# A change to a kernel

A Trainium2 kernel in raw Bass for eight cores. Each change is traced through the code before it is run; then its result is given, and at the end why.

## The inputs

The reference program's inputs, by name, type and shape, before any split over the cores:

~~~text
L0_attn_hidden_states: float32 [1, 2048, 128]
L0_attn_Wq: float32 [128, 128]
L0_attn_bq: float32 [128]
L0_attn_Wk: float32 [128, 128]
L0_attn_bk: float32 [128]
L0_attn_Wv: float32 [128, 128]
L0_attn_bv: float32 [128]
L0_attn_Wo: float32 [128, 128]
L0_attn_bo: float32 [128]
L0_attn_rel_W: float32 [3, 256]
L0_attn_rel_b: float32 [3]
L0_attn_logical_bias: float32 [16, 3]
L0_attn_gate_W: float32 [16, 128]
L0_attn_gate_b: float32 [16]
L0_ffn_Wr1: float32 [128, 64]
L0_ffn_br1: float32 [64]
L0_ffn_ln_scale: float32 [64]
L0_ffn_ln_bias: float32 [64]
L0_ffn_Wr2: float32 [64, 8]
L0_ffn_br2: float32 [8]
L0_ffn_W1: float32 [8, 128, 1024]
L0_ffn_b1: float32 [8, 1024]
L0_ffn_W2: float32 [8, 512, 128]
L0_ffn_b2: float32 [8, 128]
~~~

## The kernel

This version passes the check below. Parts that the changes do not touch are left out, as marked.

~~~python
# ... lines 1 to 4 stand in the diff
F16 = mybir.dt.float16
I32 = mybir.dt.int32
ALU = mybir.AluOpType
ACT = mybir.ActivationFunctionType
AX_X = mybir.AxisListType.X
P = 128
NCORES = 8
S, D = 2048, 128
H, HD = 16, 8
T = S // P
OWN = S // NCORES
QT = OWN // P
NS = 512
FC = S // NS
CT = NS // P
GROUPS, SIDES, GH = 4, 2, 2
SIDE = P // SIDES
PIECE = GH * HD
LOW_QUERIES, SHIFT_ROW, LOW_KEYS = PIECE, 2 * PIECE, 3 * PIECE
SHIFT_UNIT = 32.0
UQ = P // GH
UNITS = OWN // UQ
STEPS = UNITS * T
# ... lines 28 to 35 stand in the diff
CAP = 2.0 ** 62
VG, VH = 4, 2
VP = H // VH
VW = VH * HD + 1
E, F = 8, 512
FT = F // P
# ... lines 42 to 45 left out
WSCALE = 64.0
# ... lines 47 to 59 left out
def build(nc, x, consts, w1, w2, out):
    a_dram = nc.dram_tensor("a_parts", [2, OWN, 4, H], F16, kind="Internal").ap()
    ctx = ExitStack()
    with ctx:
        def sb(name, shape, dt, c=ctx):
            return c.enter_context(nc.sbuf_tensor(name, shape, dt))
        def sem(name, c=ctx):
            return c.enter_context(nc.semaphore(name))
        psS = ctx.enter_context(nc.psum_tensor("psS", [P, 2, 2 * NS], F32))
        psO = ctx.enter_context(nc.psum_tensor("psO", [P, NS], F32))
        psM = ctx.enter_context(nc.psum_tensor("psM", [P, 2, NS], F32))
        psX = ctx.enter_context(nc.psum_tensor("psX", [P, NS], F32))
# ... lines 72 to 85 left out
def rough_root(nc, act, done, g, tiles, base=0):
# ... lines 87 to 91 left out
def newton_root(nc, dve, done, g, tiles, base=0):
# ... lines 93 to 126 left out
def layer(nc, sb, sem, g):
    C, xs, banks, cst = g["C"], g["xs"], g["banks"], g["cst"]
    psS, psO, psM, psX = g["psS"], g["psO"], g["psM"], g["psX"]
    stats, mv, rstd = g["stats"], g["mv"], g["rstd"]
    a_dram, w1, w2, out = g["a_dram"], g["w1"], g["w2"], g["out"]
    with ExitStack() as ctx:
# ... lines 133 to 135 left out
        kst = sb("kst", [P, GROUPS, S], F16, ctx)
        V = sb("V", [P, T, H // VH, VW], F32, ctx)
# ... lines 138 to 143 left out
        qb = sb("qb", [P, UNITS, GROUPS, GH, UQ], F16, ctx)
# ... lines 145 to 158 left out
        ast = sb("ast", [P, QT * BLOCKS, H], F16, ctx)
        diag = sb("diag", [P, IB], F16, ctx)
        acur = sb("acur", [P, QT, BLOCKS * H, IB], F16, ctx)
        ex = sb("ex", [P, QT, 2, 2, NS], F32, ctx)
        prob = sb("prob", [P, QT, HALVES, 2, CW], F32, ctx)
        pp = sb("pp", [P, 2, 4, CW], F16, ctx)
        pst = sb("pst", [P, 2, BLOCKS, CW], F16, ctx)
        pst2 = ex[:, :, :, :, :].rearrange("p t a e n -> p (t a e n)").bitcast(F16).rearrange("p (b k) -> p b k", b=BLOCKS)
# ... lines 167 to 173 stand in the diff
        den = sb("den", [P, VH, VG], F32, ctx)
        att = sb("att", [P, VP, HD], F32, ctx)
        attT = sb("attT", [VP * HD, GH, P], F32, ctx)
# ... lines 177 to 185 left out
        same = sb("same", [P, E, E], F32, ctx)
        chosen = sb("chosen", [P, QT, E], F32, ctx)
        row = sb("row", [P, QT], F32, ctx)
        apart = sb("apart", [P, QT, E], F32, ctx)
# ... lines 190 to 195 left out
        w1p = prob[:, :, :, :, :].rearrange("p t c r k -> p (t c r k)").bitcast(F16).rearrange(
            "p (e a n) -> p e a n", e=E, a=2)
        w2s = pst[:, 1].rearrange("p b k -> p (b k)").bitcast(F32).rearrange("p (e n d) -> p e n d", e=E, n=FT)
        w1raw = [xs[:, T - 2 * F // D:, :].rearrange("p t d -> p (t d)"), xT[:, S - 2 * F:]]
        names = ["first", "later", "bn", "rs", "xn", "tr", "xt", "kc", "kh", "kl", "units", "w_small", "w_q",
                 "w_nat", "w_rel", "q_ps", "qum", "qud", "qb", "nat_ps", "nat", "turn", "gexp", "gate", "gparts", "a_out", "a_in",
                 "v_ps", "v", "v_ones", "b_ps", "ex", "add0", "add1", "add_last", "sum0", "sum1", "ln", "prob", "hi", "lo",
                 "acur", "mxs", "mxused", "mrow", "zero_sh", "sh", "sh_ps", "shrow", "zero_o", "scores",
                 "exps", "av", "osb", "o_ps", "den", "att", "attb", "aT_ps", "aT", "y_ps", "bo", "y", "st",
                 "w1_in0", "w1_in1", "w2_in", "w_sc", "w_hi", "w_lo", "b1_sc", "xn2", "xt2_ps", "xt2", "x_hi", "x_lo", "h_ps",
                 "gelu_exp", "hT_ps", "hT", "l_ps", "sig", "wd", "wT_ps", "wT", "b2_ps", "b2_in", "x2ps", "x1ps", "gl", "hd",
                 "yps", "acc", "out"]
        s = {name: sem("a_" + name, ctx) for name in names}
        for c in range(FC):
            s[f"x{c}"] = sem(f"a_x{c}", ctx)
        for half in range(HALVES):
            s[f"k_in{half}"] = sem(f"a_k_in{half}", ctx)
            for w in range(P // UQ):
                s[f"st_in{half}{w}"] = sem(f"a_st_in{half}{w}", ctx)
        for t in range(QT):
# ... lines 216 to 223 stand in the diff
        OWN_QUERIES = (1, 2)
        NATURAL = 3
        BUSY_BANKS = (7, 3)
        ROUTE = (6, 7)
        X2_BANKS, X1_BANKS = (0, 2, 4), (1, 3, 5)
        SUM_BANK = 6
# ... lines 230 to 233 left out
        def cols(c):
            return slice(c * NS, (c + 1) * NS)
        def unit(n):
            return divmod(n, P // UQ)
        def relation_sums(t, c):
            half, at = divmod(c, FC // HALVES)
# ... lines 240 to 244 left out
        def half_of(t, c):
            return t * HALVES + c
        def parts_of(t, c):
            return pp[:, half_of(t, c) % 2].rearrange("p (r n) k -> p r n k", n=2)
        with nc.Block() as block:
            @block.sync
            def _(sp):
                xv = x_view(g["x"])
                for c in range(FC):
                    sp.dma_start(xs[:, CT * c:CT * (c + 1), :], xv[:, CT * c:CT * (c + 1), :]).then_inc(s[f"x{c}"], 16)
                sp.dma_start(cst[:, N_FIRST:], g["consts"][:, N_FIRST:]).then_inc(s["later"], 16)
                def stack_keys(half):
                    sp.wait_ge(s["kl"], 2 * (half + 1))
                    here = slice(half * CW, (half + 1) * CW)
                    for first, part in ((0, kh), (LOW_QUERIES, kh), (LOW_KEYS, kl)):
                        for v in range(SIDES):
                            sp.dma_start(kst[v * SIDE + first:v * SIDE + first + PIECE, :, here],
                                         part[v * SIDE:(v + 1) * SIDE, here]).then_inc(s[f"k_in{half}"], 16)
                def stack_probabilities(t, c):
                    k = half_of(t, c)
                    sp.wait_ge(s["hi"], 2 * (k + 1))
                    sp.wait_ge(s["lo"], 2 * (k + 1))
                    if (t, c) == (0, 1):
                        for half in range(HALVES):
                            sp.wait_ge(s[f"k_in{half}"], K_INS)
                    if (t, c) == (1, 0):
                        sp.wait_ge(s["sum0"], FC)
# ... lines 272 to 281 stand in the diff
                for z in range(2):
                    sp.dma_start(a_dram[z].rearrange("(t p) a h -> p t (a h)", p=P),
                                 gparts[:, z].rearrange("p t r n h -> p t (r n h)")).then_inc(s["a_out"], 16)
# ... lines 285 to 292 stand in the diff
                def load_w1(e):
                    if e == 0:
                        sp.wait_ge(s["xn"], T)
                    elif e == 1:
                        sp.wait_ge(s["kc"], FC)
                        sp.wait_ge(s["v_ps"], FC)
                        sp.wait_ge(s["b_ps"], 3 * FC)
                    else:
                        sp.wait_ge(s["w_lo"], e - 1)
                    sp.dma_start(w1raw[e % 2], w1[e, :, :]).then_inc(s[f"w1_in{e % 2}"], 16)
# ... lines 303 to 312 stand in the diff
                sp.wait_ge(s["out"], 16 * QT)
            @block.gpsimd
            def _(pool):
                nc.gpsimd.memset(ones[:, :], 1.0).then_inc(s["w_small"], 1)
                nc.gpsimd.memset(shpad[:, :, :], 0.0).then_inc(s["zero_sh"], 1)
                pool.wait_ge(s["zero_sh"], 1)
                nc.gpsimd.memset(kst[:, :, :], SHIFT_UNIT).then_inc(s["units"], 1)
                pool.wait_ge(s["units"], 1)
                pool.wait_ge(s["first"], 16)
# ... lines 322 to 343 left out
                pool.wait_ge(s["later"], 16)
                nc.gpsimd.tensor_copy(diag[:, :], C("diag")).then_inc(s["acur"], 1)
                def diagonal(n):
                    t, w = unit(n)
                    blocks = slice(n * UB, (n + 1) * UB)
                    rows = slice(w * UB * H, (w + 1) * UB * H)
                    nc.gpsimd.tensor_tensor(
# ... lines 351 to 353 left out
                        ALU.mult).then_inc(s["acur"], 1)
# ... lines 355 to 361 left out
                def lows(t, c, first=0, classes=2):
                    end = first + classes
                    pool.wait_ge(s["hi"], 2 * half_of(t, c) + end)
# ... lines 365 to 370 stand in the diff
                    nc.gpsimd.tensor_tensor(qb[:, n], mine.rearrange("p g (a i) -> p g a i", a=1).to_broadcast(full),
                                            zm[:, :].rearrange("p (a z b) -> p a z b", a=1, b=1).to_broadcast(full),
                                            ALU.mult).then_inc(s["qb"], 1)
                pool.wait_ge(s["qud"], GROUPS)
                queries(0)
                sums(1, 0)
                sums(1, 1)
# ... lines 378 to 384 stand in the diff
                for r in range(2):
                    lows(0, 1, r, 1)
# ... lines 387 to 389 left out
                for n in range(2, UNITS):
                    queries(n)
                    diagonal(n)
# ... lines 393 to 400 stand in the diff
                def split_w1(e):
                    raw = w1raw[e % 2]
# ... lines 403 to 408 left out
                pool.wait_ge(s["lo"], 2 * QT * HALVES)
# ... lines 410 to 414 left out
            def _(act):
                act.dma_start(cst[:, 0:N_FIRST], g["consts"][:, 0:N_FIRST]).then_inc(s["first"], 16)
# ... lines 417 to 419 left out
                def tokens(c):
                    act.wait_ge(s["tr"], c + 1)
                    nc.scalar.copy(xT[:, cols(c)], banks[TRANSPOSED[c % 2]]).then_inc(s["xt"], 1)
                def high_keys(c):
                    act.wait_ge(s["kc"], c + 1)
                    nc.scalar.activation(kh[:, cols(c)], banks[KEYS[c]], ACT.Identity, bias=C("bkC")).then_inc(s["kh"], 1)
                def high_queries():
                    act.wait_ge(s["w_q"], 4)
                    for gr in range(GROUPS):
                        act.wait_ge(s["q_ps"], gr // 2 * 2 + 2)
                        nc.scalar.activation(qum[:, gr, :], banks[OWN_QUERIES[gr // 2]][:, gr % 2 * OWN:(gr % 2 + 1) * OWN],
                                             ACT.Identity, bias=bqm[:, gr:gr + 1], scale=C("qmask")).then_inc(s["qum"], 1)
                def relation_exps(c, t):
                    act.wait_ge(s["turn"], 3)
                    if c >= 2:
                        act.wait_ge(s[f"sum{t}"], c - 1)
# ... lines 436 to 441 left out
                def logarithm(t, c, r):
                    act.wait_ge(s[f"sum{t}"], (c + 1) * FC // HALVES)
                    a = prob[:, t, c, r, :]
                    nc.scalar.activation(a, a, ACT.Ln, bias=1.0).then_inc(s["ln"], 1)
                def probability(t, c, r):
                    act.wait_ge(s["ln"], 2 * half_of(t, c) + r + 1)
                    a = prob[:, t, c, r, :]
                    nc.scalar.activation(a, a, ACT.Exp, scale=-1.0).then_inc(s["prob"], 1)
                def probabilities(t, c):
# ... lines 451 to 460 stand in the diff
                                   banks[VALUES[c % 2]].rearrange("p (t g n) -> p t g n", t=CT, g=H // VH)).then_inc(s["v"], 1)
                root(0)
# ... lines 463 to 476 left out
                relation_exps(0, 1)
                high_keys(3)
# ... lines 479 to 485 stand in the diff
                    relation_exps(2, t)
                values(2)
                relation_exps(3, 0)
# ... lines 489 to 494 stand in the diff
                    row = SIDE + SHIFT_ROW
                    nc.scalar.copy(qb[row:row + GH, n].rearrange("p g z i -> p (g z i)"),
                                   psX[row:row + GH, :]).then_inc(s["shrow"], 1)
                def exps(k):
                    act.wait_ge(s["scores"], k + 1)
# ... lines 500 to 502 left out
                def copy_outputs(n):
                    act.wait_ge(s["av"], T * (n + 1))
                    if n > 0:
                        act.wait_ge(s["o_ps"], n)
                    nc.scalar.copy(osb[:, :], psO[:, 0:VH * P]).then_inc(s["osb"], 1)
                def copy_transposed(n):
# ... lines 509 to 512 left out
                    nc.scalar.copy(attT[:, :, w * UQ:(w + 1) * UQ],
                                   psX[0:VP * HD, 2 * P:3 * P].rearrange("p (z i) -> p z i", z=GH)).then_inc(s["aT"], 1)
                def copy_tokens(t):
                    act.wait_ge(s["xt2_ps"], t + 1)
                    nc.scalar.copy(xT2[:, t, :], banks[ROUTE[t]][:, 0:P]).then_inc(s["xt2"], 1)
# ... lines 518 to 526 left out
                def copy_hidden(t):
                    act.wait_ge(s["hT_ps"], t + 1)
                    nc.scalar.copy(hT[:, t, :], banks[ROUTE[t]][0:R1, 2 * P:3 * P]).then_inc(s["hT"], 1)
                def sigmoid(t):
                    act.wait_ge(s[f"r{t}"], 10)
                    f, scale = ((ACT.Exp, -1.0), (ACT.Tanh, 0.5))[t]
                    nc.scalar.activation(apart[:, t, :], apart[:, t, :], f, scale=scale).then_inc(s["sig"], 1)
                def gelu(n):
                    t, e, ft, _ = hidden(n)
# ... lines 536 to 540 left out
                    nc.scalar.activation(G[:, n % PACE, :], banks[X2_BANKS[n % PACE]][:, 0:P], ACT.Gelu_apprx_tanh,
                                         bias=b1s[:, e, FT + ft:FT + ft + 1], scale=1.0 / WSCALE).then_inc(s["gl"], 1)
                shift_rows(0)
                pieces = [(step, 1, c, r) for c in range(HALVES) for step in (logarithm, probability) for r in range(2)]
                beside = dict(zip((2, 4, 6, 8, 10, 16, 18, 20), pieces))
                beside.update({ROUTE_AT["copy_tokens"]: (copy_tokens, 0), ROUTE_AT["router_gelu"]: (router_gelu, 0),
                               ROUTE_AT["copy_hidden"]: (copy_hidden, 0), ROUTE_AT["sigmoid"]: (sigmoid, 0)})
                for k in range(STEPS):
                    n, j = divmod(k, T)
# ... lines 550 to 556 stand in the diff
                        step(*which)
                    if j == ROWS_AT and n + 1 < UNITS:
                        shift_rows(n + 1)
                act.preload_act_table_set("gelu_apprx_tanh_and_others")
                copy_outputs(UNITS - 1)
                beside = {LAST_AT["copy_transposed"]: copy_transposed, LAST_AT["copy_tokens"]: copy_tokens,
# ... lines 563 to 569 left out
            def _(dve):
# ... lines 571 to 637 left out
                nc.vector.scalar_tensor_tensor(gtop[:, :, :], gate2, 1.0 / SHIFT_UNIT,
                                               dL[:, 2:3, H:].to_broadcast([P, UNITS, HPS]), ALU.mult, ALU.mult).then_inc(s["gate"], 1)
# ... lines 640 to 653 left out
                def cap_last():
                    dve.wait_ge(s["add_last"], FC // HALVES)
                    a = prob[:, 0, HALVES - 1, :, :]
# ... lines 657 to 680 stand in the diff
                        dve.wait_ge(s["sh_ps"], n)
                    for z in range(GH):
                        half = slice(z * UQ, (z + 1) * UQ)
                        nc.vector.scalar_tensor_tensor(
                            shpad[half, :, :].rearrange("p g (v r) -> p g v r", v=SIDES)[:, :, :, SHIFT_ROW + z],
                            mrow[half, :].rearrange("p (g v) -> p g v", v=SIDES), -1.0 / SHIFT_UNIT,
                            gtop[half, n, :].rearrange("p (g v) -> p g v", v=SIDES), ALU.mult,
                            ALU.subtract).then_inc(s["sh"], 1)
                def shift_rows(n):
                    dve.wait_ge(s["sh_ps"], n + 1)
                    dve.wait_ge(s["qb"], n + 1)
                    nc.vector.tensor_copy(qb[SHIFT_ROW:SHIFT_ROW + GH, n].rearrange("p g z i -> p (g z i)"),
                                          psX[SHIFT_ROW:SHIFT_ROW + GH, :]).then_inc(s["shrow"], 1)
# ... lines 694 to 778 left out
                def count(t):
# ... lines 780 to 782 left out
                    nc.vector.tensor_tensor(flat(same), flat(same), C("before"), ALU.mult).then_inc(done, 1)
# ... lines 784 to 839 left out
                    nc.vector.scalar_tensor_tensor(xs[:, t, :], banks[SUM_BANK][:, 0:P], down_wts[:, t, e:e + 1], xs[:, t, :],
                                                   ALU.mult, ALU.add).then_inc(s["acc"], 1)
# ... lines 842 to 875 stand in the diff
                        token_statistics(0)
                        token_root(0)
# ... lines 878 to 900 left out
                beside = {LAST_AT["residual"]: residual, LAST_AT["token_statistics"]: token_statistics,
# ... lines 902 to 918 left out
            def _(pe):
                pe.wait_ge(s["first"], 16)
                def tokens(c):
                    for t in range(CT * c, CT * (c + 1)):
# ... lines 923 to 925 left out
                        ins = nc.tensor.transpose(banks[TRANSPOSED[c % 2]][:, t % CT * P:(t % CT + 1) * P], xn[:, t, :], C("ident"))
# ... lines 927 to 930 left out
                def natural():
                    pe.wait_ge(s["w_nat"], 3)
                    for t in range(QT):
                        ins = nc.tensor.matmul(banks[NATURAL][:, t * (2 + H):(t + 1) * (2 + H)], xT[:, t * P:(t + 1) * P],
                                               wnat[:, 0:2 + H], start=True, stop=True)
                    for n in range(UNITS):
                        for z in range(GH):
                            ins = nc.tensor.matmul(banks[NATURAL][z * UQ:(z + 1) * UQ, P + n * HPS:P + (n + 1) * HPS],
                                                   xT[:, n * UQ:(n + 1) * UQ],
                                                   wnat[:, 2 + H + z * HPS:2 + H + (z + 1) * HPS], start=True, stop=True)
                    ins.then_inc(s["nat_ps"], 1)
# ... lines 942 to 946 left out
                def logits(c, r):
# ... lines 948 to 955 left out
                    nc.tensor.matmul(banks[row % 4], dJb[:, r, :], xT[:, cols(c)], start=True, stop=True).then_inc(s["b_ps"], 1)
                def values(c):
# ... lines 958 to 960 left out
                        pe.wait_ge(s["kl"], c + 3)
                    for t in range(CT):
# ... lines 963 to 1029 stand in the diff
                    if j == 0 and n > 0:
                        pe.wait_ge(s["osb"], n)
                    for a in range(VP // VG):
                        for r in range(VG):
                            at = a * VG + r
                            ins = nc.tensor.matmul(psO[32 * r:32 * r + VW, a * P:(a + 1) * P], V[:, j, at, :],
                                                   ET[:, k % 2, at * P:(at + 1) * P], start=j == 0 and a == 0,
                                                   stop=j == T - 1, skip_group_check=True)
# ... lines 1038 to 1045 stand in the diff
                def out_transpose(n):
                    pe.wait_ge(s["attb"], n + 1)
                    nc.tensor.transpose(psX[0:VP * HD, 2 * P:3 * P], att[:, :, :].rearrange("p h d -> p (h d)"),
                                        C("ident")).then_inc(s["aT_ps"], 1)
                def out_project(t):
                    pe.wait_ge(s["aT"], 2 * (t + 1))
                    wo = C("woT").rearrange("p (z d) -> p z d", z=GH)
                    for z in range(GH):
                        ins = nc.tensor.matmul(psX[:, 3 * P:], attT[:, z, :], wo[0:VP * HD, z, :], start=z == 0, stop=z == GH - 1)
                    ins.then_inc(s["y_ps"], 1)
                def transpose_tokens(t):
                    pe.wait_ge(s["xn2"], t + 1)
                    if t == 0:
                        pe.wait_ge(s["mxused"], MAXS * UNITS)
# ... lines 1060 to 1077 left out
                def up(n):
                    t, e, ft, _ = hidden(n)
# ... lines 1080 to 1087 left out
                    for half, done, used, bank in ((1, "x2ps", "gl", X2_BANKS[n % PACE]), (0, "x1ps", "hd", X1_BANKS[n % PACE])):
# ... lines 1089 to 1091 left out
                        for k, (wpart, xpart) in enumerate(((0, 0), (0, 1), (1, 0))):
                            ins = nc.tensor.matmul(banks[bank][:, 0:P], w1p[:, e, wpart, here], xp[:, xpart, t, :],
                                                   start=k == 0, stop=k == 2)
                        ins.then_inc(s[done], 1)
                def down(to, ft):
# ... lines 1097 to 1103 left out
                    ins = nc.tensor.matmul(banks[SUM_BANK][:, 0:P], hid[:, to % 2, ft, :], w2s[:, e, ft, :],
                                           start=ft == 0, stop=ft == FT - 1)
                    if ft == FT - 1:
                        ins.then_inc(s["yps"], 1)
# ... lines 1108 to 1118 left out
                keys(2)
                keys(3)
                for r in range(3):
# ... lines 1122 to 1152 stand in the diff
                pe.wait_ge(s["v_ones"], 1)
                pe.wait_ge(s["ex"], EXPS * FC)
                keep_busy(BUSY_BANKS[1], WARM[1])
# ... lines 1156 to 1184 stand in the diff
                    if k in beside:
                        beside[k](0)
                up(0)
                times_v(STEPS - 1)
                transpose_weights(0)
                up(1)
                weighted_b2(0)
                outputs(UNITS - 1)
                beside = {LAST_AT["out_transpose"]: out_transpose, LAST_AT["out_project"]: out_project,
# ... lines 1194 to 1204 left out
                for part in range(FT):
                    down(QT * E - 1, part)
def x_view(x):
    return x.rearrange("(t p) d -> p t d", p=P)
def max_of(m):
    c, rest = divmod(m, SIDES * GROUPS)
# ... lines 1211 to 1221 stand in the diff
LAST_AT = {"normalize": 1, "out_transpose": 4, "copy_transposed": 4, "out_project": 5, "residual": 5, "token_statistics": 6,
           "token_root": 7, "normalize_tokens": 13, "transpose_tokens": 15, "copy_tokens": 15, "low_tokens": 16,
           "router_hidden": 17, "router_statistics": 17, "router_variance": 18, "router_root": 19, "normalize_router": 25,
           "router_gelu": 27, "transpose_hidden": 29, "copy_hidden": 29, "router_logits": 31, "rank": 31, "count": 32,
           "choose": 33, "compare": 34, "sigmoid": 36, "weigh": 37, "transpose_weights": 40, "copy_weights": 40,
           "weighted_b2": 43, "add_b2": 43}
CAP_AT = 26
# ... lines 1229 to 1234 left out
def kernel(**inputs):
# ... lines 1236 to 1240 left out
    def put(name, a):
        packed[:, AT[name]] = a
# ... lines 1243 to 1267 left out
    put("zmask", np.tile(np.repeat(np.eye(GH, dtype=np.float32), HD, axis=0), (P // PIECE, 1)))
    put("gateb2", np.repeat(by_side(g["attn_gate_b"]).reshape(GH, HPS), UQ, axis=0))
    bias = g["attn_logical_bias"]
    sides = np.repeat(by_side(bias).reshape(GH, HPS, 3).transpose(0, 2, 1), UQ, axis=0)
    put("bias", np.concatenate([np.broadcast_to(bias.T, (P, 3, H)), sides], 2).reshape(P, -1))
    bv = g["attn_bv"].reshape(VP, GH, HD).transpose(1, 0, 2)
    put("bv", np.repeat(bv.reshape(GH, VP * HD), UQ, axis=0))
    for name, src in (("bo", "attn_bo"), ("relb", "attn_rel_b"), ("gateb", "attn_gate_b"),
# ... lines 1276 to 1282 stand in the diff
    put("before", np.tri(E, E, -1, dtype=np.float32).reshape(1, -1))
    put("b1", g["ffn_b1"].reshape(E, 2 * FT, P).transpose(2, 0, 1).reshape(P, -1))
    shared = {"consts": packed, "w1": np.ascontiguousarray(inputs["L0_ffn_W1"]),
              "w2": np.ascontiguousarray(inputs["L0_ffn_W2"])}
    x = np.asarray(inputs["L0_attn_hidden_states"])[0]
    in_maps = [{"x": np.ascontiguousarray(np.concatenate([x[c * OWN:], x[:c * OWN]])), **shared} for c in range(NCORES)]
# ... lines 1289 to 1294 left out
~~~

## The check

Each version is built for the chip and then run in the instruction-level simulator with its race detector on. The run must end, and the outputs must be finite and agree with the reference within bounds. A version can fail by a data race, a semaphore race, a deadlock, NaN or inf, wrong values, a read of memory that it has not written, or a refusal by the build. The simulator fills memory that was never written with NaN and refuses most reads of bytes that still belong to an earlier tile.

## Change 1, to the kernel above

~~~diff
--- before.py
+++ after.py
@@ -1,4 +1,5 @@
 from contextlib import ExitStack
+from dataclasses import dataclass
 import concourse.bass as bass
 from concourse import mybir
 F32 = mybir.dt.float32
@@ -28,8 +29,8 @@
 PAIRS = GROUPS * FC
 MAXS = SIDES * PAIRS
 HPS = H // SIDES
-IB = 16
-BLOCKS = P // IB
+IB = 8
+BLOCKS = P // IB // SIDES
 HALVES = 2
 CW = S // HALVES
 JC = CW // P
@@ -167,7 +168,7 @@
         stacks = {(0, 0): pst[:, 0], (0, 1): pst[:, 1], (1, 0): pst2, (1, 1): pst[:, 0]}
         kh = pst[:, 1, 0:2, :].rearrange("p a n -> p (a n)")
         kl = pst[:, 1, 2:4, :].rearrange("p a n -> p (a n)")
-        mx = sb("mx", [P, HPS, FC], F32, ctx)
+        mx = sb("mx", [P, MAXS], F32, ctx)
         mrow = sb("mrow", [P, HPS], F32, ctx)
         shpad = sb("shpad", [P, GROUPS, P], F32, ctx)
         osb = sb("osb", [P, VH * P], F32, ctx)
@@ -216,8 +217,8 @@
             for name in ("ag", "rs", "h", "hrs", "hg", "r", "w"):
                 s[f"{name}{t}"] = sem(f"e_{name}{t}", ctx)
         K_INS = 16 * 3 * SIDES
-        UB = UQ // IB
-        ST_INS = 16 * 2 * UB
+        UB = UQ // IB // SIDES
+        ST_INS = 16 * 2 * SIDES * UB
         QSCALE = float(HD) ** -0.5
         TRANSPOSED = VALUES = (7, 4)
         KEYS = (5, 6, 7, 4)
@@ -272,10 +273,11 @@
                         sp.wait_ge(s["sum1"], FC)
                     if (t, c) == (1, 1):
                         sp.wait_ge(s["scores"], T + JC)
-                    for b in range(BLOCKS):
+                    for b in range(SIDES * BLOCKS):
                         for z in range(2):
-                            sp.dma_start(stacks[t, c][z * (P // 2):(z + 1) * (P // 2), b, :],
-                                         pp[b * IB:(b + 1) * IB, k % 2]).then_inc(s[f"st_in{c}{b // UB}"], 16)
+                            first = b % SIDES * SIDE + z * (SIDE // 2)
+                            sp.dma_start(stacks[t, c][first:first + SIDE // 2, b // SIDES, :],
+                                         pp[b * IB:(b + 1) * IB, k % 2]).then_inc(s[f"st_in{c}{b // SIDES // UB}"], 16)
                 sp.wait_ge(s["units"], 1)
                 stack_keys(0)
                 sp.wait_ge(s["gparts"], 2 * QT)
@@ -285,8 +287,10 @@
                 stack_keys(1)
                 sp.wait_ge(s["a_out"], 16 * 2)
                 for z in range(2):
-                    sp.dma_start(ast[z * (P // 2):(z + 1) * (P // 2), :, :],
-                                 a_dram[z].rearrange("(b i) a h -> (i a) b h", i=IB)).then_inc(s["a_in"], 16)
+                    from_queries = a_dram[z].rearrange("(b v i) a h -> v (i a) b h", v=SIDES, i=IB)
+                    for v in range(SIDES):
+                        first = v * SIDE + z * (SIDE // 2)
+                        sp.dma_start(ast[first:first + SIDE // 2, :, :], from_queries[v]).then_inc(s["a_in"], 16)
                 for c in range(HALVES):
                     stack_probabilities(0, c)
                 stack_probabilities(1, 0)
@@ -303,10 +307,10 @@
                 for e in range(2):
                     load_w1(e)
                 stack_probabilities(1, 1)
+                for e in range(2, E):
+                    load_w1(e)
                 sp.wait_ge(s["scores"], 2 * T)
                 sp.dma_start(w2s, w2.rearrange("e (n p) d -> p e n d", p=P)).then_inc(s["w2_in"], 16)
-                for e in range(2, E):
-                    load_w1(e)
                 for t in range(QT):
                     sp.wait_ge(s["acc"], E * (t + 1))
                     sp.dma_start(out[t * P:(t + 1) * P, :], xs[:, t, :]).then_inc(s["out"], 16)
@@ -365,6 +369,12 @@
                     a = parts_of(t, c)
                     nc.gpsimd.tensor_tensor(a[:, first:end, 1, :], prob[:, t, c, first:end, :], a[:, first:end, 0, :],
                                             ALU.subtract).then_inc(s["lo"], classes)
+                def highs(t, c):
+                    for w in range(P // UQ):
+                        pool.wait_ge(s[f"st_in{c}{w}"], ST_INS)
+                    for r in range(2):
+                        pool.wait_ge(s["prob"], 2 * half_of(t, c) + r + 1)
+                        nc.gpsimd.tensor_copy(parts_of(t, c)[:, r, 0, :], prob[:, t, c, r, :]).then_inc(s["hi"], 1)
                 def queries(n):
                     full = [P, GROUPS, GH, UQ]
                     mine = qud[:, :, n * UQ:(n + 1) * UQ]
@@ -378,7 +388,7 @@
                 lows(0, 0)
                 for c in range(FC // HALVES, FC):
                     sums(0, c)
-                pool.wait_ge(s["a_in"], 16 * 2)
+                pool.wait_ge(s["a_in"], 16 * 2 * SIDES)
                 pool.wait_ge(s["acur"], 1)
                 diagonal(0)
                 queries(1)
@@ -393,8 +403,9 @@
                 nc.gpsimd.tensor_tensor(xs[:, 0:QT, :], xs[:, 0:QT, :],
                                         C("bo").rearrange("p (a d) -> p a d", a=1).to_broadcast([P, QT, D]),
                                         ALU.add).then_inc(s["bo"], 1)
-                lows(1, 0)
-                lows(1, 1)
+                for c in range(HALVES):
+                    highs(1, c)
+                    lows(1, c)
                 b1 = C("b1").rearrange("p (e n) -> p e n", e=E)
                 nc.gpsimd.tensor_copy(b1s[:, :, FT:], b1[:, :, FT:]).then_inc(s["b1_sc"], 1)
                 nc.gpsimd.tensor_scalar(b1s[:, :, 0:FT], b1[:, :, 0:FT], WSCALE, 1.0, ALU.mult, ALU.mult).then_inc(s["b1_sc"], 1)
@@ -451,10 +462,9 @@
                     for step in (logarithm, probability):
                         for r in range(2):
                             step(t, c, r)
-                def first_highs():
-                    for r in range(2):
-                        act.wait_ge(s["prob"], r + 1)
-                        nc.scalar.copy(parts_of(0, 0)[:, r, 0, :], prob[:, 0, 0, r, :]).then_inc(s["hi"], 1)
+                def highs(c, r):
+                    act.wait_ge(s["prob"], 2 * half_of(0, c) + r + 1)
+                    nc.scalar.copy(parts_of(0, c)[:, r, 0, :], prob[:, 0, c, r, :]).then_inc(s["hi"], 1)
                 def values(c):
                     act.wait_ge(s["v_ps"], c + 1)
                     nc.scalar.copy(V[:, CT * c:CT * (c + 1), :, 0:VW - 1],
@@ -479,7 +489,8 @@
                 for t in range(QT):
                     relation_exps(1, t)
                 probabilities(0, 0)
-                first_highs()
+                for r in range(2):
+                    highs(0, r)
                 values(0)
                 values(1)
                 for t in range(QT):
@@ -489,6 +500,7 @@
                 values(3)
                 relation_exps(3, 1)
                 probabilities(0, 1)
+                highs(1, 0)
                 def shift_rows(n):
                     act.wait_ge(s["sh_ps"], n + 1)
                     act.wait_ge(s["qb"], n + 1)
@@ -550,7 +562,7 @@
                     exps(k)
                     if n > 0 and j == 0:
                         copy_outputs(n - 1)
-                    if n > 0 and j == 6:
+                    if n > 0 and j == OUT_TRANSPOSE_AT:
                         copy_transposed(n - 1)
                     if k in beside:
                         step, *which = beside[k]
@@ -657,24 +669,23 @@
                     nc.vector.tensor_scalar(a, a, CAP, None, ALU.min).then_inc(s["sum0"], FC // HALVES)
                 def highs(t, c, r):
                     dve.wait_ge(s["prob"], 2 * half_of(t, c) + r + 1)
-                    if t > 0:
-                        for w in range(P // UQ):
-                            dve.wait_ge(s[f"st_in{c}{w}"], ST_INS)
+                    dve.wait_ge(s["hi"], 2 * half_of(t, c) + r)
                     nc.vector.tensor_copy(parts_of(t, c)[:, r, 0, :], prob[:, t, c, r, :]).then_inc(s["hi"], 1)
-                def maxima(n, lo, hi):
+                def maxima(lo, hi):
                     for m in range(lo, min(hi, MAXS)):
-                        c, gr, v = max_of(m)
-                        dve.wait_ge(s["mxs"], MAXS * n + m + 1)
-                        nc.vector.reduce_max(mx[:, SIDES * gr + v, c:c + 1], psM[:, v, :], AX_X).then_inc(s["mxused"], 1)
-                def two_maxima(n, p):
-                    c, gr, _ = max_of(SIDES * p)
-                    if p == 0:
-                        dve.wait_ge(s["mrow"], n)
-                    dve.wait_ge(s["mxs"], MAXS * n + SIDES * (p + 1))
-                    nc.vector.reduce_max(mx[:, SIDES * gr:SIDES * (gr + 1), c], psM[:, :, :], AX_X).then_inc(s["mxused"], SIDES)
+                        dve.wait_ge(s["mxs"], m + 1)
+                        nc.vector.reduce_max(mx[:, m:m + 1], psM[:, m % 2, :], AX_X).then_inc(s["mxused"], 1)
+                def more_maxima(job):
+                    if job.first:
+                        dve.wait_ge(s["mrow"], job.unit)
+                    dve.wait_ge(s["mxs"], job.done)
+                    if job.single:
+                        nc.vector.reduce_max(mx[:, job.m:job.m + 1], psX[:, :], AX_X).then_inc(s["mxused"], 1)
+                    else:
+                        nc.vector.reduce_max(mx[:, job.m:job.m + 2], psM[:, :, :], AX_X).then_inc(s["mxused"], 2)
                 def shift(n):
                     dve.wait_ge(s["mxused"], MAXS * (n + 1))
-                    nc.vector.reduce_max(mrow[:, :], mx[:, :, :], AX_X).then_inc(s["mrow"], 1)
+                    nc.vector.reduce_max(mrow[:, :], mx[:, :].rearrange("p (c h) -> p h c", c=FC), AX_X).then_inc(s["mrow"], 1)
                     dve.wait_ge(s["mrow"], n + 1)
                     dve.wait_ge(s["zero_sh"], 1)
                     if n > 0:
@@ -842,34 +853,26 @@
                 sums(0)
                 low_keys(2)
                 low_keys(3)
-                maxima(0, 0, 2)
+                maxima(0, 2)
                 sums(1)
-                maxima(0, 2, 8)
-                maxima(0, 8, 16)
-                maxima(0, 16, CAP_AT)
+                maxima(2, CAP_AT)
                 cap_last()
-                maxima(0, CAP_AT, MAXS)
+                maxima(CAP_AT, MAXS)
                 dve.wait_ge(s["v"], FC)
                 nc.vector.memset(psO[:, :], 0.0).then_inc(s["zero_o"], 1)
                 shift(0)
+                highs(0, 1, 1)
                 shift_rows(0)
-                for r in range(2):
-                    highs(0, 1, r)
-                beside = {10 + r: (highs, 1, 0, r) for r in range(2)}
-                beside.update({T + 6 + r: (highs, 1, 1, r) for r in range(2)})
                 for k in range(STEPS):
                     n, j = divmod(k, T)
-                    for of, p in PAIRS_AT[k]:
-                        two_maxima(of, p)
+                    for job in MAXIMA_AT[k]:
+                        more_maxima(job)
                     if n + 1 < UNITS and j == ROWS_AT:
                         shift_rows(n + 1)
-                    if n > 0 and j == 3:
+                    if n > 0 and j == OUTPUTS_AT:
                         normalize(n - 1)
-                    if n > 0 and n % 2 == 0 and j == 8:
+                    if n > 0 and n % 2 == 0 and j == PROJECT_AT:
                         residual(n // 2 - 1)
-                    if k in beside:
-                        step, *which = beside[k]
-                        step(*which)
                     if n + 1 < UNITS and j == SHIFT_AT:
                         shift(n + 1)
                     if k == ROUTE_AT["token_statistics"]:
@@ -963,67 +966,90 @@
                         ins = nc.tensor.matmul(banks[VALUES[c % 2]][:, t * P:(t + 1) * P],
                                                xT[:, (CT * c + t) * P:(CT * c + t + 1) * P], C("wvT"), start=True, stop=True)
                     ins.then_inc(s["v_ps"], 1)
-                def maxima(n, lo, hi):
+                def max_product(n, m, out):
+                    c, gr, v = max_of(m)
+                    side = slice(v * SIDE, (v + 1) * SIDE)
+                    nc.tensor.matmul(out, qb[side, n, gr].rearrange("p z i -> p (z i)"), kst[side, gr, cols(c)],
+                                     start=True, stop=True).then_inc(s["mxs"], 1)
+                def maxima(lo, hi):
                     for m in range(lo, hi):
-                        c, gr, v = max_of(m)
                         if m == 0:
-                            pe.wait_ge(s["qb"], n + 1)
-                        if MAXS * n + m >= 2:
-                            pe.wait_ge(s["mxused"], MAXS * n + m - 1)
-                        side = slice(v * SIDE, (v + 1) * SIDE)
-                        nc.tensor.matmul(psM[:, v, :], qb[side, n, gr].rearrange("p z i -> p (z i)"),
-                                         kst[side, gr, cols(c)], start=True, stop=True).then_inc(s["mxs"], 1)
-                def two_maxima(n, p):
-                    c, gr, _ = max_of(SIDES * p)
-                    if p == 0:
-                        pe.wait_ge(s["qb"], n + 1)
-                    pe.wait_ge(s["mxused"], MAXS * n + SIDES * p)
-                    for v in range(SIDES):
-                        side = slice(v * SIDE, (v + 1) * SIDE)
-                        nc.tensor.matmul(psM[:, v, :], qb[side, n, gr].rearrange("p z i -> p (z i)"),
-                                         kst[side, gr, cols(c)], start=True, stop=True).then_inc(s["mxs"], 1)
+                            pe.wait_ge(s["qb"], 1)
+                        if m >= 2:
+                            pe.wait_ge(s["mxused"], m - 1)
+                        max_product(0, m, psM[:, m % 2, :])
+                def more_maxima(job):
+                    if job.first:
+                        pe.wait_ge(s["qb"], job.unit + 1)
+                    pe.wait_ge(s["mxused"], job.free)
+                    if job.single:
+                        if job.outputs_done > 0:
+                            pe.wait_ge(s["aT"], job.outputs_done)
+                        if job.outputs_done > 1:
+                            pe.wait_ge(s["y"], job.outputs_done // 2)
+                        max_product(job.unit, job.m, psX[:, :])
+                    else:
+                        for v in range(SIDES):
+                            max_product(job.unit, job.m + v, psM[:, v, :])
                 def keep_busy(bank, times, width=NS):
                     for _ in range(times):
                         nc.tensor.matmul(banks[bank][:, 0:width], kst[:, 0, 0:P], kst[:, 0, 0:width], start=True, stop=True)
                 def shift_transpose(n):
-                    if n > 1:
-                        pe.wait_ge(s["aT"], n - 1)
-                        pe.wait_ge(s["y"], n // 2 - (n % 2 == 0))
                     pe.wait_ge(s["sh"], GH * (n + 1))
                     for gr in range(GROUPS):
                         ins = nc.tensor.transpose(psX[:, gr * P:(gr + 1) * P], shpad[:, gr, :], C("ident"))
                     ins.then_inc(s["sh_ps"], 1)
                 def score_bank(k, v):
                     return psS[:, k % 2, v * NS:(v + 1) * NS]
-                def biases(k, v):
+                def bias(k, block, v, own):
                     n, j = divmod(k, T)
                     t, w = unit(n)
                     c, jj = divmod(j, JC)
-                    if v == 0 and j == 0:
+                    rows = v if own else 1 - v
+                    side, b, at = slice(rows * SIDE, (rows + 1) * SIDE), w * UB + block, (SIDES * block + rows) * IB
+                    return nc.tensor.matmul(score_bank(k, v).rearrange("p (h i) -> p h i", h=HPS)[:, :, at:at + IB],
+                                            stacks[t, c][side, b, jj * P:(jj + 1) * P],
+                                            acur[side, t, b * H + HPS * v:b * H + HPS * (v + 1), :],
+                                            start=own and block == 0, stop=not own and block == UB - 1,
+                                            skip_group_check=True)
+                def own_biases(k):
+                    n, j = divmod(k, T)
+                    t, w = unit(n)
+                    c, jj = divmod(j, JC)
+                    if j == 0:
                         pe.wait_ge(s["acur"], n + 2)
-                    if v == 0 and jj == 0:
+                    if jj == 0:
                         pe.wait_ge(s[f"st_in{c}{w}"], ST_INS * (t + 1))
-                    if v == 0 and k == 0:
+                    if k == 0:
                         pe.wait_ge(s["ex"], EXPS * FC)
-                    if v == 0 and k >= 2:
+                    if k >= 2:
                         pe.wait_ge(s["exps"], k - 1)
-                    for i in range(UB):
-                        b = w * UB + i
-                        nc.tensor.matmul(score_bank(k, v).rearrange("p (h i) -> p h i", h=HPS)[:, :, i * IB:(i + 1) * IB],
-                                         stacks[t, c][:, b, jj * P:(jj + 1) * P],
-                                         acur[:, t, b * H + HPS * v:b * H + HPS * (v + 1), :], start=i == 0, stop=False,
-                                         skip_group_check=True)
-                def products(k):
+                    for block in range(UB):
+                        for v in range(SIDES):
+                            bias(k, block, v, True)
+                def other_biases(k, apart):
+                    for block in range(UB + apart):
+                        if block < UB:
+                            ins = bias(k, block, 0, False)
+                        if block >= apart:
+                            ins = bias(k, block - apart, 1, False)
+                    return ins
+                def product(k, gr, v):
+                    n, j = divmod(k, T)
+                    side = slice(v * SIDE, (v + 1) * SIDE)
+                    return nc.tensor.matmul(score_bank(k, v)[:, gr * P:(gr + 1) * P], kst[side, gr, j * P:(j + 1) * P],
+                                            qb[side, n, gr].rearrange("p z i -> p (z i)"), start=False, stop=False,
+                                            skip_group_check=True)
+                def products(k, apart):
                     n, j = divmod(k, T)
                     if j == 0:
                         pe.wait_ge(s["shrow"], SIDES * (n + 1))
-                    for gr in range(GROUPS):
-                        for v in range(SIDES):
-                            side = slice(v * SIDE, (v + 1) * SIDE)
-                            ins = nc.tensor.matmul(score_bank(k, v)[:, gr * P:(gr + 1) * P], kst[side, gr, j * P:(j + 1) * P],
-                                                   qb[side, n, gr].rearrange("p z i -> p (z i)"), start=False,
-                                                   stop=gr == GROUPS - 1, skip_group_check=True)
-                    ins.then_inc(s["scores"], 1)
+                    for gr in range(GROUPS + apart):
+                        if gr < GROUPS:
+                            ins = product(k, gr, 0)
+                        if gr >= apart:
+                            ins = product(k, gr - apart, 1)
+                    return ins
                 def times_v(k):
                     n, j = divmod(k, T)
                     pe.wait_ge(s["exps"], k + 1)
@@ -1038,8 +1064,7 @@
                     ins.then_inc(s["av"], 1)
                 def outputs(n):
                     pe.wait_ge(s["osb"], n + 1)
-                    if n >= 2 and n % 2 == 0:
-                        pe.wait_ge(s["y"], n // 2)
+                    pe.wait_ge(s["mxused"], SINGLES_DONE[n])
                     for a in range(VP // VG):
                         ins = nc.tensor.transpose(psX[:, a * P:(a + 1) * P], osb[:, a * P:(a + 1) * P], C("ident"))
                     ins.then_inc(s["o_ps"], 1)
@@ -1122,31 +1147,31 @@
                     logits(1, r)
                 pe.wait_ge(s["kl"], 2)
                 pe.wait_ge(s["k_in0"], K_INS)
-                maxima(0, 0, 4)
+                maxima(0, 4)
                 logits(2, 0)
                 pe.wait_ge(s["later"], 16)
                 values(0)
-                maxima(0, 4, 8)
+                maxima(4, 8)
                 values(1)
-                maxima(0, 8, 10)
+                maxima(8, 10)
                 logits(2, 1)
-                maxima(0, 10, 12)
+                maxima(10, 12)
                 logits(2, 2)
-                maxima(0, 12, 14)
+                maxima(12, 14)
                 logits(3, 0)
-                maxima(0, 14, 16)
+                maxima(14, 16)
                 values(2)
                 pe.wait_ge(s["k_in1"], K_INS)
-                maxima(0, 16, 18)
+                maxima(16, 18)
                 logits(3, 1)
-                maxima(0, 18, 20)
+                maxima(18, 20)
                 logits(3, 2)
-                maxima(0, 20, 22)
+                maxima(20, 22)
                 values(3)
                 pe.wait_ge(s["v"], FC - 1)
                 keep_busy(BUSY_BANKS[0], WARM[3])
                 for m in range(22, MAXS):
-                    maxima(0, m, m + 1)
+                    maxima(m, m + 1)
                     if m < MAXS - 1:
                         keep_busy(BUSY_BANKS[0], WARM[0] + 4 * (m == CAP_AT + 1))
                 pe.wait_ge(s["v"], FC)
@@ -1156,29 +1181,32 @@
                 shift_transpose(0)
                 keep_busy(BUSY_BANKS[1], WARM[2])
                 for k in range(2):
-                    for v in range(2):
-                        biases(k, v)
+                    own_biases(k)
+                for k in range(2):
+                    other_biases(k, 0)
                 beside = {ROUTE_AT["transpose_tokens"]: transpose_tokens, ROUTE_AT["router_hidden"]: router_hidden,
                           ROUTE_AT["transpose_hidden"]: transpose_hidden, ROUTE_AT["router_logits"]: router_logits}
                 for k in range(STEPS):
                     n, j = divmod(k, T)
+                    apart = 0 if k < 2 or MAXIMA_AT[k] else 1
                     if k > 1:
-                        for v in range(2):
-                            biases(k, v)
-                    products(k)
-                    for of, p in PAIRS_AT[k][:1]:
-                        two_maxima(of, p)
+                        own_biases(k)
+                    scored = products(k, apart)
+                    if k < 2:
+                        scored.then_inc(s["scores"], 1)
+                    for job in MAXIMA_AT[k]:
+                        more_maxima(job)
+                    if k > 1:
+                        other_biases(k, 2 * apart).then_inc(s["scores"], 1)
                     if k == 1:
                         pe.wait_ge(s["zero_o"], 1)
                     if k > 0:
                         times_v(k - 1)
-                    for of, p in PAIRS_AT[k][1:]:
-                        two_maxima(of, p)
-                    if n > 0 and j == 2:
+                    if n > 0 and j == OUTPUTS_AT:
                         outputs(n - 1)
-                    if n > 0 and j == 4:
+                    if n > 0 and j == OUT_TRANSPOSE_AT:
                         out_transpose(n - 1)
-                    if n > 0 and n % 2 == 0 and j == 7:
+                    if n > 0 and n % 2 == 0 and j == PROJECT_AT:
                         out_project(n // 2 - 1)
                     if n + 1 < UNITS and j == ROWS_AT:
                         shift_transpose(n + 1)
@@ -1211,11 +1239,38 @@
     return c, rest // SIDES, rest % SIDES
 SHIFT_AT = 13
 ROWS_AT = SHIFT_AT + 1
-PAIRS_AT = [[] for _ in range(STEPS)]
-for _n in range(1, UNITS):
-    _start, _end = max(0, T * (_n - 2) + SHIFT_AT + 1), T * (_n - 1) + SHIFT_AT + 1
-    for _p in range(PAIRS):
-        PAIRS_AT[_start + _p * (_end - _start) // PAIRS].append((_n, _p))
+OUTPUTS_AT, OUT_TRANSPOSE_AT, PROJECT_AT = 2, 4, 6
+@dataclass
+class Maxima:
+    unit: int
+    m: int
+    single: bool
+    first: bool
+    free: int
+    done: int
+    outputs_done: int
+def maxima_jobs(first_unit, later_units):
+    at, done, used = [[] for _ in range(STEPS)], MAXS, [MAXS, 0]
+    singles_done = [0] * UNITS
+    for n in range(1, UNITS):
+        begin = T * (n - 1)
+        steps = [(begin + j, single) for single, chosen in enumerate(first_unit if n == 1 else later_units) for j in chosen]
+        next_m = [0, 2 * sum(not single for _, single in steps)]
+        for i, (k, single) in enumerate(sorted(steps)):
+            count = 1 if single else 2
+            at[k].append(Maxima(n, next_m[single], bool(single), i == 0, used[single], done + count,
+                                k // T if k % T > PROJECT_AT else 0))
+            next_m[single] += count
+            done += count
+            used[single] = done
+            if single:
+                for later in range(max(1, k // T + (k % T > OUTPUTS_AT)), UNITS + 1):
+                    singles_done[later - 1] = done
+        assert next_m[1] == MAXS
+    return at, singles_done
+MAXIMA_AT, SINGLES_DONE = maxima_jobs(
+    (range(0, 12), range(2, 10)),
+    ((-2, -1, 0, 1, 2, 3, 4, 5, 8, 9, 10, 11, 12), (0, 8, 9, 10, 11, 12)))
 ROUTE_AT = {"token_statistics": 47, "transpose_tokens": 50, "copy_tokens": 50, "low_tokens": 52, "router_hidden": 52,
             "router_statistics": 53, "router_gelu": 56, "after_gelu": 57, "transpose_hidden": 58, "copy_hidden": 58,
             "router_logits": 59, "rank": 60, "sigmoid": 62, "weigh": 63}
@@ -1276,7 +1331,7 @@
                       ("br1", "ffn_br1"), ("lns", "ffn_ln_scale"), ("lnb", "ffn_ln_bias"), ("br2", "ffn_br2")):
         put(name, g[src][None, :])
     put("ident", np.eye(P, dtype=np.float32))
-    put("diag", np.tile(np.repeat(np.eye(IB, dtype=np.float32), 4, axis=0), (2, 1)))
+    put("diag", np.tile(np.repeat(np.eye(IB, dtype=np.float32), 4, axis=0), (2 * SIDES, 1)))
     put("wr1", g["ffn_Wr1"])
     packed[:R1, AT["wr2"]] = g["ffn_Wr2"]
     packed[:E, AT["b2"]] = g["ffn_b2"]
~~~

### Trace

1. Hunks in order.
 - Import of `dataclass`.
 - `IB` 16→8, `BLOCKS = P // IB // SIDES` = 8.
 - `mx` becomes [P, 32].
 - `UB` = 64//8//2 = 4, `ST_INS` = 256.
 - The stack DMAs run over 16 b and 2 z; `ast` is loaded by four DMAs.
 - `load_w1(2..7)` moves ahead of the `w2s` load.
 - Pool gains `highs` for t=1; the `a_in` wait becomes 64.
 - ACT `highs(c, r)` takes half 0 and class 0 of half 1; `copy_transposed` moves to j=4.
 - DVE gets `highs(0,1,1)`, job-driven maxima, and new places for normalize and residual.
 - PE gets `max_product`, singles into psX, own/other biases of 64 rows, moved `scores` increments and dropped aT/y waits.
 - The schedule table is new, and `diag` is tiled 4 times.

2. Stack DMAs: do shapes and counts agree? Destination `stacks[t, c][first:first + SIDE // 2, b // SIDES, :]` is [32, 1024]; source `pp[b*8:(b+1)*8, k%2]` is [8, 4, 1024], the same 32768 elements. For b=0, first = 0, 32; b=1, 64, 96; b=15, block 7 at 64, 96. All 128 partitions of 8 blocks are filled. The semaphore index is b//2//4: b 0..7 give w=0, 8..15 give w=1. Each collects 8·2·16 = 256 = `ST_INS`. Counts close.

3. Does `ast` follow the same row order? `"(b v i) a h -> v (i a) b h"` on [256, 4, 16] gives v=2, i=8, b=16, so each piece is [32, 16, 16] against `ast[32 rows, QT*BLOCKS=16, 16]`. Row is 4i+a, as in pp. `diag` is repeat(eye(8), 4) = [32, 8], tiled 4 = 128 rows. Four DMAs add 64 and the wait is 16·2·2 = 64. The body of `diagonal` and the width of `diag` in the constant table are left out; the slices that are shown use UB=4 and are consistent.

4. Bias columns. `at = (SIDES*block + rows)*8`: own v=0 writes 0, 16, 32, 48; other v=0 (rows=1) writes 8, 24, 40, 56. Together they cover the 64 queries for each of 8 heads. The operands are [64, 128] and [64, 8, 8], both at partition 0 or both at 64. Legal.

5. Accumulation flags. In bank v the first matmul is own block 0 with start=True, after `exps >= k-1` frees the slot. It clears the whole bank's bits. Later matmuls all have start=False, so the first touch overwrites and the next adds. For k≥2 products come before the other biases: columns of the other side are overwritten by products, then added to. For k=0, 1 the order is other biases, then products; the sum is equal. The stop flag on a piece has no hardware effect according to the Trainium skill's PSUM page.

6. Can two row tiles write one bank at once? Own work sends rows 0-63 to bank v0 and rows 64-127 to bank v1; the other biases cross over. With apart=1 products end p(3,v0), p(2,v1), p(3,v1); then comes other v0, on rows 64-127. Two matmuls of that same row tile, 128 columns each, stand between p(3,v0) and the first crossing write of bank v0. For bank v1, the crossing write on rows 0-63 comes after three 64-column ones on rows 64-127 queued behind p(3,v1). With jobs, apart=0, and 512-column max products stand between. At k=0, 1 `own_biases(1)` separates `own_biases(0)` from `other_biases(0)`, and `other_biases(0)` separates the pair for k=1; products(0) follow eight matmuls of k=1. The TensorE page says matmuls start and end in program order, so no overlap is found.

7. `scores`: for k<2 it rises on the last product, for k>1 on the last other bias. It reaches k+1 once everything for k is complete. The sync wait `T + JC` = 24 still covers all reads of `pst[:, 0]` by k=0..7 and 16..23; `2*T` = 32 covers `pst[:, 1]` before `w2s`.

8. `hi` order: ACT gives 1, 2, then 3 from highs(1,0). DVE waits `2*1+1` = 3 and gives 4. Pool's `lows(0,1,1,1)` waits 4 before Pool gives 5..8. Pool's `highs(1,0)` waits `st_in00`, `st_in01` ≥ 256, so slot 0 of pp has been read by the DMA; highs(1,1) waits for `st_in1*` for slot 1. `lows(1,0)` waits hi 6, ordering the Q7 cores. The increments are ordered.

9. Does Pool hang there? prob 5..8 come from ACT beside k=2..20; PE for those steps needs t=0 stacks, acur and qb, all issued earlier by Pool. PE k=32 needs (1,0), whose prob values are produced by k=10. No cycle.

10. Maxima table. Unit 1: 12 pairs + 8 singles = 24+8 = 32. Later: 13 pairs + 6 singles = 26+6 = 32. Totals of mxused: 32, 64, 96, 128. Pair m is even, so v=0, 1 match psM slots. `mx` index m = 8c + 2gr + v, and `"p (c h) -> p h c"` yields h=(gr v), the order of `mrow`. First job of unit 2 is at k=14, waits qb≥3 and on DVE mrow≥2, given by shift(1) at k=13. The last job of each unit is at j≤12, before shift at 13.

11. psX sharing, the riskiest. Unit 1 singles at k=2..9 come after products(0) waited for shrow 2, so both shift_rows reads are over. Single to single: `free` is the count after the previous single, and DVE reads in that order. Single at k=16: products(16) waited for shrow 4. `outputs(0)` at k=18 waits `SINGLES_DONE[0]`, which the k=16 single set (later = 1). Singles at j=8..12 of unit 1 wait aT≥1, which follows attb and osb use; in unit 2 aT≥2 and y≥1, covering the projection at j=6.

12. The removed waits of `shift_transpose`: n=2 is issued at k=30, after singles that waited aT 1, and `sh` follows mrow, which follows every mxused of that unit. n=3 at k=46 is behind aT 2 and y 1. The removed y wait of `outputs(2)` at k=50 is behind the same y 1. Both close by PE order.

13. Does the earlier placement deadlock? At j=2 PE issues jobs, then outputs; DVE does the same jobs, then normalize. At j=4 PE waits for attb, already reachable; ACT runs exps(j=4), whose scores PE has given, then copy_transposed. PE at j=6 waits for aT, then DVE residual gives y for the single at j=8. No loop.

14. w1 order: load e waits w_lo≥e-1, at most 6; the printed Pool lines before `split_w1` need, among others, hi, lo, prob and `st_in`, not w2. The split body is left out. `w1p` over prob starts after lo 8, which now follows Pool's own prob reads. w2 simply arrives later.

15. Names: `apart` is local to the PE function, whose printed code does not read the tensor. `PAIRS_AT` has no printed use left. acur's row shrinks by half overall.

16. Forecast: no fault is found. The riskiest access is a single maximum into psX between outputs and shift transposes; it is closed by `pe.wait_ge(s["aT"], job.outputs_done)` with the y wait, and by `pe.wait_ge(s["mxused"], SINGLES_DONE[n])`. The remaining risk is in the left-out lines and row-tile timing. A pass is expected.

Verdict before the run: it passes the check (chance of passing: 85 in 100).

### Result

The version failed with a data race.

~~~text
PsumBankConflict: PSUM bank conflict (core 0): PE WRITE(psS) and the earlier PE WRITE(psS) both use PSUM bank 0, partitions 0-31, and nothing orders them: the earlier instruction is PE instruction #125 and engine PE is only synchronized with PE instructions through #107. PSUM collision: two Tensor Engine matmuls from different row tiles (stationary operands at SBUF partitions 0 and 64, tiling mode 64x128) write the same PSUM bank quadrant (partitions 0-127 and 0-127) without ordering. The PE array runs different row tiles of one tiling mode concurrently; on trn2 this is NRT error 1004 (PSUM_COLLISION) at 4 or more fp32 columns per matmul and silently wrong sums at 1-2 columns.
Prior Instruction I-2094 :  PE Matmult out=[dt.float32@psS_set+48:[[2048, 128], [64, 8], [1, 8]]] in=[dt.float16@acur_set+384:[[2048, 64], [1, 64]], dt.float16@pst_set+3072:[[16384, 64], [1, 128]]] start_tensor_calc=False stop_tensor_calc=False tile_size=(64, 128) tile_position=(0, 0) 
Current Instruction I-2104 :  PE Matmult out=[dt.float32@psS_set+8:[[2048, 128], [64, 8], [1, 8]]] in=[dt.float16@acur_set+131072:[[2048, 64], [1, 64]], dt.float16@pst_set+1048576:[[16384, 64], [1, 128]]] start_tensor_calc=False stop_tensor_calc=False tile_size=(64, 128) tile_position=(64, 0) 
~~~

## Trying a fix

Step 6 looked at this hazard and trusted issue order, which does not order row tiles. I-2094 is `own_biases(0)`, block 3, v=0: column 48, rows 0-63, bank 0. Ten matmuls later I-2104 is `other_biases(0)`, block 0, v=0: column 8, rows 64-127, same bank. PE #125 precedes it, while PE has synchronized only through #107. The set-off is the split of the 128-row bias matmul into `bias(..., True)` and `bias(..., False)`. The same slip recurs where `products(0)` and `products(1)` follow the other biases, and for every k>1 where `other_biases(k, 2 * apart)` follows own biases and products. One repair makes PE wait for completion at each crossing. A counter raised by the last matmul before it does so, and keeps the 64-row biases.

~~~diff
--- before.py
+++ after.py
@@ -206,5 +206,5 @@
                  "w1_in0", "w1_in1", "w2_in", "w_sc", "w_hi", "w_lo", "b1_sc", "xn2", "xt2_ps", "xt2", "x_hi", "x_lo", "h_ps",
                  "gelu_exp", "hT_ps", "hT", "l_ps", "sig", "wd", "wT_ps", "wT", "b2_ps", "b2_in", "x2ps", "x1ps", "gl", "hd",
-                 "yps", "acc", "out"]
+                 "yps", "acc", "out", "tiles"]
         s = {name: sem("a_" + name, ctx) for name in names}
         for c in range(FC):
@@ -1027,5 +1027,6 @@
                     for block in range(UB):
                         for v in range(SIDES):
-                            bias(k, block, v, True)
+                            ins = bias(k, block, v, True)
+                    return ins
                 def other_biases(k, apart):
                     for block in range(UB + apart):
@@ -1182,7 +1183,11 @@
                 keep_busy(BUSY_BANKS[1], WARM[2])
                 for k in range(2):
-                    own_biases(k)
+                    owned = own_biases(k)
+                owned.then_inc(s["tiles"], 1)
+                pe.wait_ge(s["tiles"], 1)
                 for k in range(2):
-                    other_biases(k, 0)
+                    crossed = other_biases(k, 0)
+                crossed.then_inc(s["tiles"], 1)
+                pe.wait_ge(s["tiles"], 2)
                 beside = {ROUTE_AT["transpose_tokens"]: transpose_tokens, ROUTE_AT["router_hidden"]: router_hidden,
                           ROUTE_AT["transpose_hidden"]: transpose_hidden, ROUTE_AT["router_logits"]: router_logits}
@@ -1195,7 +1200,10 @@
                     if k < 2:
                         scored.then_inc(s["scores"], 1)
+                    else:
+                        scored.then_inc(s["tiles"], 1)
                     for job in MAXIMA_AT[k]:
                         more_maxima(job)
                     if k > 1:
+                        pe.wait_ge(s["tiles"], k + 1)
                         other_biases(k, 2 * apart).then_inc(s["scores"], 1)
                     if k == 1:
~~~

`tiles` reaches 1 after the first own biases, 2 after the first other biases, and k+1 after the products of each k from 2. Each wait follows its increment on PE, so it cannot deadlock, and later increments follow the wait. Reuse of a score slot is already ordered through `scores` and `exps`. One more semaphore is taken, and the total in use is not fully printed. Another fault in left-out lines could still show, so a pass is likely but not certain. Chance of passing: 82 in 100.

The patched version passed the check.

The run confirms that the `tiles` waits order every crossing the check sees, though the patched version was not run on a chip. It cures the fault and keeps the 64-row biases. It gives up any overlap of the two row tiles across a crossing, so the order no longer rests on the spacing that `apart` sets there. For k<2 one wait covers both score slots, slightly more order than needed. The printed lines show no other place to mend.

## Why change 1 failed

The Trainium skill's PSUM page decides it: different row tiles must not access one bank at the same time, and software must ensure it. Before the change, biases used all 128 rows and the matmuls of side `v` in `products` wrote only bank `v`, so no score bank received both 64-row tiles. The page measured collisions for such pairs. Whether these spaced matmuls overlap on a chip was not run, so harm there is unclear.

The trace in hindsight. Step 6 went wrong. It asked the right question, "Can two row tiles write one bank at once?", and closed it with "The TensorE page says matmuls start and end in program order, so no overlap is found."

Start order and end order do not make executions disjoint. The same page starts packed row tiles about 4 ns apart. Counting intervening matmuls assumed that spacing was synchronization.

Step 9 is loose in one place. Its "all issued earlier by Pool" fits `acur` and `qb`, while the t=0 stacks are DMAs that the sync engine issues.

Step 16 inherits the error of step 6: it finds no fault and calls the `psX` sharing the riskiest access, while the fault lay in `psS`. It did keep row-tile timing as a remaining risk. The patched version leaves the `psX` waits as they were and passes.

To carry over. When a change lets two row tiles of one tiling mode write the same quadrant of one PSUM bank, as by splitting a full-height matmul, look for a completion wait or an explicit drain between the last write of one row tile and the first of the other; issue order and intervening matmuls do not replace it.
